# A change to a kernel

A Trainium2 kernel in raw Bass. Each change is traced through the code before it is run; then its result is given, and at the end why.

## The inputs

From the reference program:

~~~python
kernel_name = 'mk_cond_resid_d2_seqx_r4_b7c9f4'
_drawn_inputs = setup_inputs
def setup_inputs(seed: int=0):
    np.random.seed(seed)
    _w = jnp.asarray
    def _rec_inputs():
        import jax
        import jax.numpy as jnp
        _rk = jax.random.key(seed)
        x = -0.000125 + 0.9999 * jax.random.normal(jax.random.fold_in(_rk, 1), (32, 256, 256), jnp.float32)
        _lenS = 256 - jax.random.randint(jax.random.fold_in(_rk, 7), (32,), 0, max(1, 256 // 4) + 1, jnp.int32)
        _lenS2 = 256 - jax.random.randint(jax.random.fold_in(_rk, 8), (32,), 0, max(1, 256 // 4) + 1, jnp.int32)
        cond_1024 = 0.00782532 + 1.00527 * jax.random.normal(jax.random.fold_in(_rk, 11), (32, 256), jnp.float32)
        return (x, cond_1024)
    x, cond_1024 = _rec_inputs()
    def _L0_cond_setup():
        import jax, jax.numpy as jnp
        import numpy as np
        INV_SQRT2 = 0.7071067811865476
        key = jax.random.key(seed)
        k1, k2, k3, k4 = jax.random.split(key, 4)
        B, N, d = (8, 1024, 256)
        scale = 1.0 / np.sqrt(d)
        return {'v': jax.random.normal(k1, (B, N, d), dtype=jnp.float32), 'q_pool': jax.random.normal(k2, (B, d), dtype=jnp.float32), 'W1': jax.random.normal(k3, (d, d), dtype=jnp.float32) * scale, 'b1': jnp.zeros((d,), dtype=jnp.float32), 'W2': jax.random.normal(k4, (d, d), dtype=jnp.float32) * scale, 'b2': jnp.zeros((d,), dtype=jnp.float32)}
    _L0_cond_all = _L0_cond_setup()
    _L0_cond_in = {k: v for k, v in _L0_cond_all.items() if k in ('W1', 'b1', 'W2', 'b2')}
    del _L0_cond_all
    def _L1_cond_setup():
        import jax, jax.numpy as jnp
        import numpy as np
        N, T, D, H = (64, 128, 256, 256)
        key = jax.random.key(seed)
        k1, k2, k3, k4 = jax.random.split(key, 4)
        x = jax.random.normal(k1, (N, T, D), dtype=jnp.float32)
        h0 = jax.random.normal(k2, (N, H), dtype=jnp.float32)
        Wx = jax.random.normal(k3, (D, H), dtype=jnp.float32) / np.sqrt(D)
        Wh = jax.random.normal(k4, (H, H), dtype=jnp.float32) / np.sqrt(H)
        b = jnp.zeros((H,), dtype=jnp.float32)
        return {'x': x, 'h0': h0, 'Wx': Wx, 'Wh': Wh, 'b': b}
    _L1_cond_all = _L1_cond_setup()
    _L1_cond_in = {k: v for k, v in _L1_cond_all.items() if k in ('Wx', 'Wh', 'b')}
    del _L1_cond_all
    return {'x': x, 'cond_1024': cond_1024, 'L0_cond_W1': _L0_cond_in['W1'], 'L0_cond_b1': _L0_cond_in['b1'], 'L0_cond_W2': _L0_cond_in['W2'], 'L0_cond_b2': _L0_cond_in['b2'], 'L1_cond_Wx': _L1_cond_in['Wx'], 'L1_cond_Wh': _L1_cond_in['Wh'], 'L1_cond_b': _L1_cond_in['b']}
def setup_inputs(seed=0):
    import zlib
    import numpy as np
    out = dict(_drawn_inputs(seed))
    spreads = {'L0_cond_b1': (0.0, 0.8), 'L0_cond_b2': (0.0, 0.8), 'L1_cond_b': (0.0, 0.475)}
    factors = {}
    for name, (base, spread) in spreads.items():
        noise = np.random.default_rng([zlib.crc32(name.encode()), seed]).standard_normal(out[name].shape)
        drawn = base * np.exp(spread * noise) if base else spread * noise
        out[name] = jnp.asarray(drawn.astype(out[name].dtype))
    for name, factor in factors.items():
        out[name] = (out[name] * factor).astype(out[name].dtype)
    return out
~~~

## The kernel

This version passes the check below.

~~~python
from contextlib import ExitStack
import concourse.bass as bass
from concourse import mybir
F32 = mybir.dt.float32
BF16 = mybir.dt.bfloat16
F16 = mybir.dt.float16
ALU = mybir.AluOpType
ACT = mybir.ActivationFunctionType
AX = mybir.AxisListType.X
P = 128
DMA = 16
I32 = mybir.dt.int32
EXPONENT = 0x7F000000
def build(nc, x, w1_cond, w2, wx, wh, b_rows, out):
    CHUNKS, HALVES, N = x.shape[1:]
    D = HALVES * P
    B = w1_cond.shape[2] - D - 2
    CS = N // B
    T = CHUNKS * CS
    assert (B, D, T, CS) == (32, 256, 256, 16)
    BLOCKS = [(0, 0), (0, 1), (1, 1), (1, 0)]
    SPLIT = 3 * P
    with ExitStack() as ctx:
        def sb(name, shape, dt=F32):
            return ctx.enter_context(nc.sbuf_tensor(name, shape, dt))
        def sem(name):
            return ctx.enter_context(nc.semaphore(name))
        w1_t = sb("w1_t", [P, HALVES, D + B + 2])
        w2_t = sb("w2_t", [P, HALVES, D])
        wx_sb = sb("wx_sb", [P, HALVES, D])
        wh_floor = sb("wh_floor", [P, 1 + HALVES * D])
        wh_sb = wh_floor[:, 1:]
        half_b = sb("half_b", [P, HALVES, 2])
        ones = sb("ones", [P, P], BF16)
        small = sb("small", [P, P], BF16)
        largest = sb("largest", [P, 1])
        scale_t = sb("scale_t", [P, 1])
        unscale = sb("unscale", [P, 1])
        wh_a = sb("wh_a", [P, SPLIT], F16)
        wh_b = sb("wh_b", [P, SPLIT], F16)
        wh_last = sb("wh_last", [P, P])
        h0 = sb("h0", [P, HALVES, B])
        scales = sb("scales", [P, 256], BF16)
        gate_consts = sb("gate_consts", [P, 2])
        gate_terms = sb("gate_terms", [P, 2])
        b_parts = sb("b_parts", [P, D])
        z = sb("z", [P, HALVES, B])
        tanh_z = sb("tanh_z", [P, HALVES, B])
        silu2 = sb("silu2", [P, HALVES, B])
        g_t = sb("g_t", [P, HALVES, B])
        x1 = sb("x1", [P, CHUNKS, HALVES, N])
        h_t = sb("h_t", [P, CHUNKS, HALVES, N])
        h1 = sb("h1", [P, 2, HALVES, B], F16)
        h2 = sb("h2", [P, 2, HALVES, B], F16)
        banks = [[ctx.enter_context(nc.psum_tensor(f"banks_{s}{e}", [P, HALVES, 512], F32)) for e in range(2)]
                 for s in range(2)]
        bank = [[[b[:, m, :] for m in range(HALVES)] for b in slot] for slot in banks]
        pre = [[[b[:, 0:N // 2].rearrange("p (s b) -> p s b", b=B) for b in parity] for parity in slot]
               for slot in bank]
        scale_ps = bank[1][1][1][:, 256:257]
        COPIES = 4
        z_ps = [[bank[1][0][m][:, 256 + layer * P:256 + (layer + 1) * P].rearrange("p (n b) -> p n b", b=B)
                 for m in range(HALVES)] for layer in range(2)]
        b_loaded = sem("b_loaded")
        w1_loaded = [sem(f"w1_loaded_{k}") for k in range(HALVES)]
        w2_loaded = sem("w2_loaded")
        wx_loaded = sem("wx_loaded")
        wh_loaded = sem("wh_loaded")
        x_first_loaded = sem("x_first_loaded")
        x_loaded = [sem(f"x_loaded_{c}") for c in range(CHUNKS)]
        ones_ready = sem("ones_ready")
        half_b_ready = sem("half_b_ready")
        b_cleared = sem("b_cleared")
        b_ready = sem("b_ready")
        floor_ready = sem("floor_ready")
        small_ready = sem("small_ready")
        consts_ready = sem("consts_ready")
        largest_ready = sem("largest_ready")
        scale_product = sem("scale_product")
        unscale_ready = sem("unscale_ready")
        scale_ready = sem("scale_ready")
        h0_ready = sem("h0_ready")
        scales_ready = sem("scales_ready")
        terms_ready = sem("terms_ready")
        wh_a_ready = sem("wh_a_ready")
        wh_b_ready = sem("wh_b_ready")
        wh_last_ready = sem("wh_last_ready")
        z1_product = sem("z1_product")
        z2_product = sem("z2_product")
        z_ready = sem("z_ready")
        tanh_z1_ready = sem("tanh_z1_ready")
        tanh_z2_ready = sem("tanh_z2_ready")
        silu_ready = sem("silu_ready")
        g_ready = sem("g_ready")
        x1_ready = sem("x1_ready")
        pre_ready = [sem(f"pre_ready_{m}") for m in range(HALVES)]
        h1_ready = [sem(f"h1_ready_{m}") for m in range(HALVES)]
        h_ready = sem("h_ready")
        h2_ready = [sem(f"h2_ready_{m}") for m in range(HALVES)]
        out_ready = sem("out_ready")
        out_stored = sem("out_stored")
        STORES = [(c, 0, CS, (c + 1) * CS // 2) for c in range(CHUNKS - 1)]
        STORES += [(CHUNKS - 1, 0, 8, T // 2 - 4), (CHUNKS - 1, 8, 4, T // 2 - 2), (CHUNKS - 1, 12, 2, T // 2 - 1),
                   (CHUNKS - 1, 14, 2, T // 2)]
        FIRST = N // 2
        BIAS_AT = {7: (0, 0), 8: (0, 1), 11: (1, 0), 12: (1, 1)}
        def high_half(tile):
            return tile.bitcast(BF16).rearrange("p (n two) -> p n two", two=2)[:, :, 1]
        block = ctx.enter_context(nc.Block())
        @block.sync
        def _(sp):
            sp.dma_start(w1_t[:, 0, :], w1_cond[:, 0, :]).then_inc(w1_loaded[0], DMA)
            sp.dma_start(wh_sb, wh).then_inc(wh_loaded, DMA)
            sp.dma_start(w2_t[:], w2).then_inc(w2_loaded, DMA)
            sp.dma_start(x1[:, 0, :, 0:FIRST], x[:, 0, :, 0:FIRST]).then_inc(x_first_loaded, DMA)
            sp.dma_start(wx_sb[:], wx).then_inc(wx_loaded, DMA)
            sp.dma_start(x1[:, 0, :, FIRST:N], x[:, 0, :, FIRST:N]).then_inc(x_loaded[0], DMA)
            sp.wait_ge(w2_loaded, DMA)
            sp.wait_ge(wx_loaded, DMA)
            for c in range(1, CHUNKS):
                sp.dma_start(x1[:, c, :, :], x[:, c, :, :]).then_inc(x_loaded[c], DMA)
            for c, first, steps, count in STORES:
                sp.wait_ge(out_ready, count)
                cols = slice(first * B, (first + steps) * B)
                sp.dma_start(out[:, c, :, cols], h_t[:, c, :, cols]).then_inc(out_stored, DMA)
            sp.wait_ge(out_stored, DMA * len(STORES))
        @block.gpsimd
        def _(pool):
            nc.gpsimd.memset(b_parts[:], 0.0).then_inc(b_cleared, 1)
        @block.scalar
        def _(act):
            act.dma_start(w1_t[:, 1, :], w1_cond[:, 1, :]).then_inc(w1_loaded[1], DMA)
            act.wait_ge(b_cleared, 1)
            act.dma_start(b_parts[32:97:32, :], b_rows).then_inc(b_loaded, DMA)
            act.wait_ge(half_b_ready, 1)
            for m in range(HALVES):
                act.wait_ge(z1_product, m + 1)
                nc.scalar.activation(tanh_z[:, m, :], z_ps[0][m][:, 0, :], ACT.Tanh, bias=half_b[:, m, 0:1],
                                     scale=0.5).then_inc(tanh_z1_ready, 1)
                nc.scalar.activation(z[:, m, :], z_ps[0][m][:, 0, :], ACT.Identity, bias=w1_t[:, m, D + B:D + B + 1])\
                    .then_inc(z_ready, 1)
            act.wait_ge(unscale_ready, 1)
            unscale_reg = act.alloc_register("unscale_reg")
            act.reg_load(unscale_reg, unscale[0:1, 0:1].bitcast(I32))
            for m in range(HALVES):
                act.wait_ge(z2_product, m + 1)
                nc.scalar.activation(tanh_z[:, m, :], z_ps[1][m][:, 0, :], ACT.Tanh, bias=half_b[:, m, 1:2],
                                     scale=0.25).then_inc(tanh_z2_ready, 1)
            for t in range(T):
                c, s = t // CS, t % CS
                z_t = banks[c % 2][s % 2][:, :, s // 2 * B:(s // 2 + 1) * B]
                act.wait_ge(pre_ready[0], t + 1)
                if t < T - 1:
                    nc.scalar.activation(h1[:, t % 2, 0, :], z_t[:, 0, :], ACT.Tanh, scale=unscale_reg).then_inc(h1_ready[0], 1)
                act.wait_ge(pre_ready[1], t + 1)
                nc.scalar.activation(h_t[:, c, :, s * B:(s + 1) * B], z_t, ACT.Tanh,
                                     scale=unscale_reg).then_inc(h_ready, 1)
                if t < T - 1:
                    nc.scalar.activation(h1[:, t % 2, 1, :], z_t[:, 1, :], ACT.Tanh, scale=unscale_reg).then_inc(h1_ready[1], 1)
        @block.tensor
        def _(pe):
            def warm_up(n, into):
                for _ in range(n):
                    nc.tensor.matmul(into[:, 256:256 + P], ones[:], ones[:], start=True, stop=True)
            def gate_layer(layer, w_t, operand, product, loaded):
                for m in range(HALVES):
                    for k in range(HALVES):
                        if m == 0 and loaded:
                            pe.wait_ge(loaded[k], DMA)
                        done = nc.tensor.matmul(z_ps[layer][m], w_t[:, k, m * P:(m + 1) * P],
                                                operand[:, k, :].unsqueeze(1).to_broadcast([P, COPIES, B]),
                                                start=(k == 0), stop=(k == HALVES - 1))
                    done.then_inc(product, 1)
            def lay_bias(c, e, m, opens=True):
                nc.tensor.matmul(pre[c % 2][e][m], high_half(b_parts[:, m * P:(m + 1) * P]), scales[:],
                                 start=opens, stop=False, skip_group_check=True)
            def lay_input(i):
                c, part = i // 16, i // 8 % 2
                e, k, m = (i % 2, i // 4 % 2, i // 2 % 2) if part else (i // 4 % 2, i // 2 % 2, i % 2)
                steps = slice(part * CS // 4, (part + 1) * CS // 4)
                moving = x1[:, c, k, :].rearrange("p (s e b) -> p s e b", e=2, b=B)[:, steps, e, :]
                return nc.tensor.matmul(pre[c % 2][e][m][:, steps, :], wx_sb[:, k, m * P:(m + 1) * P], moving,
                                        start=False, stop=False, skip_group_check=True)
            def block_of(weights, k, m):
                at = BLOCKS.index((k, m)) * P
                return weights[:, at:at + P]
            def recur(t, m, weights, h_part, start=False, stop=False):
                s = t % CS
                return nc.tensor.matmul(pre[t // CS % 2][s % 2][m][:, s // 2, :], weights, h_part,
                                        start=start, stop=stop, skip_group_check=True)
            pe.wait_ge(ones_ready, 1)
            warm_up(23, bank[1][1][0])
            gate_layer(0, w1_t, w1_t[:, :, D:D + B], z1_product, w1_loaded)
            pe.wait_ge(small_ready, 1)
            pe.wait_ge(largest_ready, 1)
            nc.tensor.matmul(scale_ps, small[:], high_half(largest[:]), start=True, stop=True).then_inc(scale_product, 1)
            warm_up(8, bank[1][1][0])
            pe.wait_ge(w2_loaded, DMA)
            pe.wait_ge(silu_ready, 1)
            gate_layer(1, w2_t, silu2, z2_product, None)
            pe.wait_ge(wh_loaded, DMA)
            pe.wait_ge(h0_ready, 1)
            for m in range(HALVES):
                for k in range(HALVES):
                    recur(0, m, block_of(wh_sb, k, m), h0[:, k, :], start=(k == 0))
            pe.wait_ge(scales_ready, 2)
            pe.wait_ge(b_ready, 2)
            lay_bias(0, 0, 0, opens=False)
            lay_bias(0, 0, 1, opens=False)
            lay_bias(0, 1, 0)
            lay_bias(0, 1, 1)
            pe.wait_ge(wx_loaded, DMA)
            for m in range(HALVES):
                for k in range(HALVES):
                    pe.wait_ge(x1_ready, k + 1)
                    done = lay_input(2 * k + m)
                done.then_inc(pre_ready[m], 1)
            def fill(t):
                c, s = t // CS + 1, t % CS
                if c < CHUNKS and s in BIAS_AT:
                    lay_bias(c, *BIAS_AT[s])
                if t == 0:
                    for i in range(4, 8):
                        pe.wait_ge(x1_ready, i // 2 + 1)
                        lay_input(i)
                elif t + 7 < CHUNKS * CS:
                    i = t + 7
                    pe.wait_ge(x1_ready, (i // 4 * 2 + i % 2 if i // 8 % 2 else i // 2) + 1)
                    lay_input(i)
                if t >= T - 7:
                    warm_up(4, bank[0][0][0])
            for t in range(T):
                if t > 0:
                    h1_last, h2_last = h1[:, (t - 1) % 2, :, :], h2[:, (t - 1) % 2, :, :]
                    h_last = h_t[:, (t - 1) // CS, 1, (t - 1) % CS * B:((t - 1) % CS + 1) * B]
                    pe.wait_ge(h1_ready[0], t)
                    if t == 1:
                        pe.wait_ge(wh_a_ready, 1)
                        pe.wait_ge(wh_b_ready, 1)
                        pe.wait_ge(wh_last_ready, 1)
                    for m in range(HALVES):
                        for weights in (wh_a, wh_b):
                            recur(t, m, block_of(weights, 0, m), h1_last[:, 0, :])
                    pe.wait_ge(h_ready, t)
                    recur(t, 0, wh_last[:], h_last)
                    pe.wait_ge(h2_ready[0], t)
                    recur(t, 0, block_of(wh_a, 0, 0), h2_last[:, 0, :], stop=True).then_inc(pre_ready[0], 1)
                    recur(t, 1, block_of(wh_a, 0, 1), h2_last[:, 0, :])
                    pe.wait_ge(h1_ready[1], t)
                    for weights in (wh_a, wh_b):
                        recur(t, 1, block_of(weights, 1, 1), h1_last[:, 1, :])
                    pe.wait_ge(h2_ready[1], t)
                    recur(t, 1, block_of(wh_a, 1, 1), h2_last[:, 1, :], stop=True).then_inc(pre_ready[1], 1)
                fill(t)
        @block.vector
        def _(dve):
            def scale(p):
                c, part = p // 8, p // 4 % 2
                e, k = (p % 2, p // 2 % 2) if part else (p // 2 % 2, p % 2)
                if p == 0:
                    dve.wait_ge(x_first_loaded, DMA)
                if p % 8 == (0 if c else 4):
                    dve.wait_ge(x_loaded[c], DMA)
                steps = slice(part * CS // 4, (part + 1) * CS // 4)
                cols = x1[:, c, k, :].rearrange("p (s e b) -> p s e b", e=2, b=B)[:, steps, e, :]
                nc.vector.tensor_tensor(cols, cols, g_t[:, k, :].unsqueeze(1).to_broadcast([P, CS // 4, B]), ALU.mult)\
                    .then_inc(x1_ready, 1)
            def add_out(t):
                c, cols = t // CS, slice(t % CS * B, (t % CS + 2) * B)
                nc.vector.scalar_tensor_tensor(out=h_t[:, c, :, cols], in0=x1[:, c, :, cols], scalar=unscale[:],
                                               in1=h_t[:, c, :, cols], op0=ALU.mult, op1=ALU.add)\
                    .then_inc(out_ready, 1)
            nc.vector.memset(ones[:], 1.0).then_inc(ones_ready, 1)
            nc.vector.memset(small[:], 2.0 ** -12).then_inc(small_ready, 1)
            nc.vector.memset(wh_floor[:, 0:1], 2.0 ** -27).then_inc(floor_ready, 1)
            nc.vector.memset(gate_consts[:, 0:1], 0.5).then_inc(consts_ready, 1)
            nc.vector.memset(gate_consts[:, 1:2], 2.5).then_inc(consts_ready, 1)
            for k in range(HALVES):
                dve.wait_ge(w1_loaded[k], DMA)
            nc.vector.tensor_scalar(half_b[:], w1_t[:, :, D + B:], 0.5, None, ALU.mult).then_inc(half_b_ready, 1)
            dve.wait_ge(b_loaded, DMA)
            nc.vector.tensor_tensor(b_parts[64:97, :], b_parts[64:97, :], high_half(b_parts[64:97, :]), ALU.subtract)\
                .then_inc(b_ready, 1)
            dve.wait_ge(b_ready, 1)
            nc.vector.tensor_tensor(b_parts[96:97, :], b_parts[96:97, :], high_half(b_parts[96:97, :]), ALU.subtract)\
                .then_inc(b_ready, 1)
            dve.wait_ge(floor_ready, 1)
            dve.wait_ge(wh_loaded, DMA)
            nc.vector.tensor_reduce(largest[:], wh_floor[:, 0:1 + SPLIT], AX, ALU.max, apply_absolute_value=True)\
                .then_inc(largest_ready, 1)
            dve.wait_ge(z_ready, HALVES)
            dve.wait_ge(tanh_z1_ready, HALVES)
            nc.vector.scalar_tensor_tensor(out=silu2[:], in0=tanh_z[:], scalar=1.0, in1=z[:],
                                           op0=ALU.add, op1=ALU.mult).then_inc(silu_ready, 1)
            dve.wait_ge(scale_product, 1)
            nc.vector.tensor_scalar(unscale[:].bitcast(I32), scale_ps.bitcast(I32), EXPONENT, None,
                                    ALU.bitwise_and).then_inc(unscale_ready, 1)
            nc.vector.tensor_scalar(scale_t[:].bitcast(I32), scale_ps.bitcast(I32), EXPONENT, EXPONENT,
                                    ALU.bitwise_and, ALU.bitwise_xor).then_inc(scale_ready, 1)
            dve.wait_ge(scale_ready, 1)
            nc.vector.tensor_scalar(h0[:], w1_t[:, :, D:D + B], scale_t[:], None, ALU.mult).then_inc(h0_ready, 1)
            nc.vector.tensor_scalar(scales[:, 0:P], ones[:], scale_t[:], None, ALU.mult).then_inc(scales_ready, 1)
            nc.vector.tensor_scalar(scales[:, P:], ones[:], scale_t[:], None, ALU.mult).then_inc(scales_ready, 1)
            dve.wait_ge(consts_ready, 2)
            nc.vector.tensor_scalar(gate_terms[:], gate_consts[:], scale_t[:], None, ALU.mult).then_inc(terms_ready, 1)
            nc.vector.tensor_scalar(wh_a[:], wh_sb[:, 0:SPLIT], scale_t[:], None, ALU.mult).then_inc(wh_a_ready, 1)
            dve.wait_ge(terms_ready, 1)
            dve.wait_ge(tanh_z2_ready, HALVES)
            nc.vector.tensor_scalar(g_t[:], tanh_z[:], gate_terms[:, 0:1], gate_terms[:, 1:2], ALU.mult, ALU.add)\
                .then_inc(g_ready, 1)
            dve.wait_ge(g_ready, 1)
            for p in range(4):
                scale(p)
            nc.vector.tensor_scalar(wh_last[:], wh_sb[:, SPLIT:], scale_t[:], None, ALU.mult).then_inc(wh_last_ready, 1)
            dve.wait_ge(wh_a_ready, 1)
            nc.vector.scalar_tensor_tensor(out=wh_b[:], in0=wh_sb[:, 0:SPLIT], scalar=scale_t[:], in1=wh_a[:],
                                           op0=ALU.mult, op1=ALU.subtract).then_inc(wh_b_ready, 1)
            scale(4)
            for t in range(T):
                c, s = t // CS, t % CS
                cols = slice(s * B, (s + 1) * B)
                for m in range(HALVES if t < T - 1 else 0):
                    dve.wait_ge(h1_ready[1] if m else h_ready, t + 1)
                    nc.vector.tensor_tensor(h2[:, t % 2, m, :], h_t[:, c, m, cols], h1[:, t % 2, m, :],
                                            ALU.subtract).then_inc(h2_ready[m], 1)
                if t == 0:
                    scale(5)
                elif t % 2 == 1 and (t + 11) // 2 < 8 * CHUNKS:
                    scale((t + 11) // 2)
                elif t % 2 == 0:
                    add_out(t - 2)
            dve.wait_ge(h2_ready[1], T - 1)
            dve.wait_ge(h_ready, T)
            add_out(T - 2)
def kernel(**inputs):
    import numpy as np
    import concourse.bacc as bacc
    from concourse.bass_utils import run_bass_kernel_spmd
    def halves_apart(a):
        return np.asarray(a).reshape(2, P, -1).transpose(1, 0, 2)
    steps, features = inputs["x"].shape[1:]
    x = np.transpose(inputs["x"], (2, 1, 0)).reshape(2, P, steps // 16, -1)
    gate_b = np.stack([inputs["L0_cond_b1"], inputs["L0_cond_b2"]], axis=1)
    w1_cond = np.concatenate([np.transpose(inputs["L0_cond_W1"]), np.transpose(inputs["cond_1024"]), gate_b], axis=1)
    b = np.asarray(inputs["L1_cond_b"])
    wh = np.asarray(inputs["L1_cond_Wh"]).reshape(2, P, 2, P)
    laid = {
        "x": x.transpose(1, 2, 0, 3),
        "w1_cond": halves_apart(w1_cond),
        "w2": halves_apart(np.transpose(inputs["L0_cond_W2"])),
        "wx": halves_apart(inputs["L1_cond_Wx"]),
        "wh": np.concatenate([wh[0, :, 0], wh[0, :, 1], wh[1, :, 1], wh[1, :, 0]], axis=1),
        "b_rows": np.stack([b, b, b]),
    }
    nc = bacc.Bacc("TRN2", target_bir_lowering=False, num_devices=1)
    arrays, args = {}, []
    for name, a in laid.items():
        a = np.ascontiguousarray(a)
        arrays[f"in_{name}"] = a
        args.append(nc.dram_tensor(f"in_{name}", a.shape, mybir.dt.from_np(a.dtype), kind="ExternalInput").ap())
    args.append(nc.dram_tensor("out_dram", laid["x"].shape, F32, kind="ExternalOutput").ap())
    build(nc, *args)
    r = run_bass_kernel_spmd(nc, [arrays], core_ids=[0])
    made = r.results[0]["out_dram"].transpose(2, 0, 1, 3).reshape(features, steps, -1)
    return np.ascontiguousarray(np.transpose(made, (2, 1, 0)))
~~~

## The check

Each version is built for the chip and then run in the instruction-level simulator with its race detector on. The run must end, and the outputs must be finite and agree with the reference within bounds. A version can fail by a data race, a semaphore race, a deadlock, NaN or inf, wrong values, a read of memory that it has not written, or a refusal by the build. The simulator fills memory that was never written with NaN and refuses most reads of bytes that still belong to an earlier tile. The race detector takes semaphore waits and drains, with what follows from them, as order. Queue order serves between TensorE's matmuls and transposes, except in the row-tile case below; on another engine it does not order a compute instruction's write after an earlier compute instruction's read, whatever the distance. It also counts as data races, when nothing orders them, two engines on one PSUM bank and 32-partition quadrant, reads included; two matmuls from different row tiles of one tiling mode into one bank and quadrant; and two Pool instructions in which different Q7 cores both read or both write the same 16 partitions, the cores being counted from each operand's start partition. A wait on an engine's compute instruction covers its earlier compute instructions. Most reads of SBUF or PSUM bytes last written under another tensor's name are refused, padding included.

## Change 1, to the kernel above

~~~diff
--- before.py
+++ after.py
@@ -45,7 +45,9 @@
         gate_terms = sb("gate_terms", [P, 2])
         b_parts = sb("b_parts", [P, D])
         z = sb("z", [P, HALVES, B])
+        table_t = sb("table_t", [P, 1])
         tanh_z = sb("tanh_z", [P, HALVES, B])
+        tanh_z2 = sb("tanh_z2", [P, HALVES, B])
         silu2 = sb("silu2", [P, HALVES, B])
         g_t = sb("g_t", [P, HALVES, B])
         x1 = sb("x1", [P, CHUNKS, HALVES, N])
@@ -59,8 +61,8 @@
                for slot in bank]
         scale_ps = bank[1][1][1][:, 256:257]
         COPIES = 4
-        z_ps = [[bank[1][0][m][:, 256 + layer * P:256 + (layer + 1) * P].rearrange("p (n b) -> p n b", b=B)
-                 for m in range(HALVES)] for layer in range(2)]
+        z_ps = [[bank[1 - layer][layer][m][:, 256:256 + P].rearrange("p (n b) -> p n b", b=B) for m in range(HALVES)]
+                for layer in range(2)]
         b_loaded = sem("b_loaded")
         w1_loaded = [sem(f"w1_loaded_{k}") for k in range(HALVES)]
         w2_loaded = sem("w2_loaded")
@@ -101,7 +103,7 @@
         out_stored = sem("out_stored")
         STORES = [(c, 0, CS, (c + 1) * CS // 2) for c in range(CHUNKS - 1)]
         STORES += [(CHUNKS - 1, 0, 8, T // 2 - 4), (CHUNKS - 1, 8, 4, T // 2 - 2), (CHUNKS - 1, 12, 2, T // 2 - 1),
-                   (CHUNKS - 1, 14, 2, T // 2)]
+                   (CHUNKS - 1, 14, 1, T // 2), (CHUNKS - 1, 15, 1, T // 2 + 1)]
         FIRST = N // 2
         BIAS_AT = {7: (0, 0), 8: (0, 1), 11: (1, 0), 12: (1, 1)}
         def high_half(tile):
@@ -132,6 +134,8 @@
             act.dma_start(w1_t[:, 1, :], w1_cond[:, 1, :]).then_inc(w1_loaded[1], DMA)
             act.wait_ge(b_cleared, 1)
             act.dma_start(b_parts[32:97:32, :], b_rows).then_inc(b_loaded, DMA)
+            act.wait_ge(consts_ready, 2)
+            nc.scalar.activation(table_t[:], gate_consts[:, 0:1], ACT.Tanh)
             act.wait_ge(half_b_ready, 1)
             for m in range(HALVES):
                 act.wait_ge(z1_product, m + 1)
@@ -144,8 +148,12 @@
             act.reg_load(unscale_reg, unscale[0:1, 0:1].bitcast(I32))
             for m in range(HALVES):
                 act.wait_ge(z2_product, m + 1)
-                nc.scalar.activation(tanh_z[:, m, :], z_ps[1][m][:, 0, :], ACT.Tanh, bias=half_b[:, m, 1:2],
+                nc.scalar.activation(tanh_z2[:, m, :], z_ps[1][m][:, 0, :], ACT.Tanh, bias=half_b[:, m, 1:2],
                                      scale=0.25).then_inc(tanh_z2_ready, 1)
+            act.wait_ge(wh_loaded, DMA)
+            act.wait_ge(scale_ready, 1)
+            nc.scalar.activation(wh_a[:], wh_sb[:, 0:SPLIT], ACT.Copy, scale=scale_t[:]).then_inc(wh_a_ready, 1)
+            nc.scalar.activation(wh_last[:], wh_sb[:, SPLIT:], ACT.Copy, scale=scale_t[:]).then_inc(wh_last_ready, 1)
             for t in range(T):
                 c, s = t // CS, t % CS
                 z_t = banks[c % 2][s % 2][:, :, s // 2 * B:(s // 2 + 1) * B]
@@ -162,15 +170,10 @@
             def warm_up(n, into):
                 for _ in range(n):
                     nc.tensor.matmul(into[:, 256:256 + P], ones[:], ones[:], start=True, stop=True)
-            def gate_layer(layer, w_t, operand, product, loaded):
-                for m in range(HALVES):
-                    for k in range(HALVES):
-                        if m == 0 and loaded:
-                            pe.wait_ge(loaded[k], DMA)
-                        done = nc.tensor.matmul(z_ps[layer][m], w_t[:, k, m * P:(m + 1) * P],
-                                                operand[:, k, :].unsqueeze(1).to_broadcast([P, COPIES, B]),
-                                                start=(k == 0), stop=(k == HALVES - 1))
-                    done.then_inc(product, 1)
+            def gate_pass(layer, k, m, w_t, operand, copies=COPIES):
+                return nc.tensor.matmul(z_ps[layer][m][:, 0:copies, :], w_t[:, k, m * P:(m + 1) * P],
+                                        operand[:, k, :].unsqueeze(1).to_broadcast([P, copies, B]),
+                                        start=(k == 0), stop=(k == HALVES - 1), skip_group_check=True)
             def lay_bias(c, e, m, opens=True):
                 nc.tensor.matmul(pre[c % 2][e][m], high_half(b_parts[:, m * P:(m + 1) * P]), scales[:],
                                  start=opens, stop=False, skip_group_check=True)
@@ -190,14 +193,24 @@
                                         start=start, stop=stop, skip_group_check=True)
             pe.wait_ge(ones_ready, 1)
             warm_up(23, bank[1][1][0])
-            gate_layer(0, w1_t, w1_t[:, :, D:D + B], z1_product, w1_loaded)
-            pe.wait_ge(small_ready, 1)
-            pe.wait_ge(largest_ready, 1)
-            nc.tensor.matmul(scale_ps, small[:], high_half(largest[:]), start=True, stop=True).then_inc(scale_product, 1)
-            warm_up(8, bank[1][1][0])
+            for m in range(HALVES):
+                for k in range(HALVES):
+                    if m == 0:
+                        pe.wait_ge(w1_loaded[k], DMA)
+                    done = gate_pass(0, k, m, w1_t, w1_t[:, :, D:D + B])
+                done.then_inc(z1_product, 1)
             pe.wait_ge(w2_loaded, DMA)
-            pe.wait_ge(silu_ready, 1)
-            gate_layer(1, w2_t, silu2, z2_product, None)
+            for k in range(HALVES):
+                pe.wait_ge(silu_ready, k + 1)
+                for m in range(HALVES):
+                    done = gate_pass(1, k, m, w2_t, silu2, copies=1 if k else COPIES)
+                    if k == HALVES - 1:
+                        done.then_inc(z2_product, 1)
+                if k == 0:
+                    pe.wait_ge(small_ready, 1)
+                    pe.wait_ge(largest_ready, 1)
+                    nc.tensor.matmul(scale_ps, small[:], high_half(largest[:]), start=True, stop=True)\
+                        .then_inc(scale_product, 1)
             pe.wait_ge(wh_loaded, DMA)
             pe.wait_ge(h0_ready, 1)
             for m in range(HALVES):
@@ -207,14 +220,14 @@
             pe.wait_ge(b_ready, 2)
             lay_bias(0, 0, 0, opens=False)
             lay_bias(0, 0, 1, opens=False)
-            lay_bias(0, 1, 0)
-            lay_bias(0, 1, 1)
             pe.wait_ge(wx_loaded, DMA)
             for m in range(HALVES):
                 for k in range(HALVES):
                     pe.wait_ge(x1_ready, k + 1)
                     done = lay_input(2 * k + m)
                 done.then_inc(pre_ready[m], 1)
+            lay_bias(0, 1, 0)
+            lay_bias(0, 1, 1)
             def fill(t):
                 c, s = t // CS + 1, t % CS
                 if c < CHUNKS and s in BIAS_AT:
@@ -265,8 +278,8 @@
                 cols = x1[:, c, k, :].rearrange("p (s e b) -> p s e b", e=2, b=B)[:, steps, e, :]
                 nc.vector.tensor_tensor(cols, cols, g_t[:, k, :].unsqueeze(1).to_broadcast([P, CS // 4, B]), ALU.mult)\
                     .then_inc(x1_ready, 1)
-            def add_out(t):
-                c, cols = t // CS, slice(t % CS * B, (t % CS + 2) * B)
+            def add_out(t, steps=2):
+                c, cols = t // CS, slice(t % CS * B, (t % CS + steps) * B)
                 nc.vector.scalar_tensor_tensor(out=h_t[:, c, :, cols], in0=x1[:, c, :, cols], scalar=unscale[:],
                                                in1=h_t[:, c, :, cols], op0=ALU.mult, op1=ALU.add)\
                     .then_inc(out_ready, 1)
@@ -284,34 +297,37 @@
             dve.wait_ge(b_ready, 1)
             nc.vector.tensor_tensor(b_parts[96:97, :], b_parts[96:97, :], high_half(b_parts[96:97, :]), ALU.subtract)\
                 .then_inc(b_ready, 1)
+            def silu(m):
+                dve.wait_ge(z_ready, m + 1)
+                dve.wait_ge(tanh_z1_ready, m + 1)
+                nc.vector.scalar_tensor_tensor(out=silu2[:, m, :], in0=tanh_z[:, m, :], scalar=1.0, in1=z[:, m, :],
+                                               op0=ALU.add, op1=ALU.mult).then_inc(silu_ready, 1)
+            silu(0)
             dve.wait_ge(floor_ready, 1)
             dve.wait_ge(wh_loaded, DMA)
             nc.vector.tensor_reduce(largest[:], wh_floor[:, 0:1 + SPLIT], AX, ALU.max, apply_absolute_value=True)\
                 .then_inc(largest_ready, 1)
-            dve.wait_ge(z_ready, HALVES)
-            dve.wait_ge(tanh_z1_ready, HALVES)
-            nc.vector.scalar_tensor_tensor(out=silu2[:], in0=tanh_z[:], scalar=1.0, in1=z[:],
-                                           op0=ALU.add, op1=ALU.mult).then_inc(silu_ready, 1)
+            silu(1)
             dve.wait_ge(scale_product, 1)
+            nc.vector.tensor_scalar(scale_t[:].bitcast(I32), scale_ps.bitcast(I32), EXPONENT, EXPONENT,
+                                    ALU.bitwise_and, ALU.bitwise_xor).then_inc(scale_ready, 1)
             nc.vector.tensor_scalar(unscale[:].bitcast(I32), scale_ps.bitcast(I32), EXPONENT, None,
                                     ALU.bitwise_and).then_inc(unscale_ready, 1)
-            nc.vector.tensor_scalar(scale_t[:].bitcast(I32), scale_ps.bitcast(I32), EXPONENT, EXPONENT,
-                                    ALU.bitwise_and, ALU.bitwise_xor).then_inc(scale_ready, 1)
             dve.wait_ge(scale_ready, 1)
             nc.vector.tensor_scalar(h0[:], w1_t[:, :, D:D + B], scale_t[:], None, ALU.mult).then_inc(h0_ready, 1)
+            dve.wait_ge(consts_ready, 2)
+            nc.vector.tensor_scalar(gate_terms[:], gate_consts[:], scale_t[:], None, ALU.mult).then_inc(terms_ready, 1)
             nc.vector.tensor_scalar(scales[:, 0:P], ones[:], scale_t[:], None, ALU.mult).then_inc(scales_ready, 1)
             nc.vector.tensor_scalar(scales[:, P:], ones[:], scale_t[:], None, ALU.mult).then_inc(scales_ready, 1)
-            dve.wait_ge(consts_ready, 2)
-            nc.vector.tensor_scalar(gate_terms[:], gate_consts[:], scale_t[:], None, ALU.mult).then_inc(terms_ready, 1)
-            nc.vector.tensor_scalar(wh_a[:], wh_sb[:, 0:SPLIT], scale_t[:], None, ALU.mult).then_inc(wh_a_ready, 1)
             dve.wait_ge(terms_ready, 1)
-            dve.wait_ge(tanh_z2_ready, HALVES)
-            nc.vector.tensor_scalar(g_t[:], tanh_z[:], gate_terms[:, 0:1], gate_terms[:, 1:2], ALU.mult, ALU.add)\
-                .then_inc(g_ready, 1)
-            dve.wait_ge(g_ready, 1)
-            for p in range(4):
-                scale(p)
-            nc.vector.tensor_scalar(wh_last[:], wh_sb[:, SPLIT:], scale_t[:], None, ALU.mult).then_inc(wh_last_ready, 1)
+            for m in range(HALVES):
+                dve.wait_ge(tanh_z2_ready, m + 1)
+                nc.vector.tensor_scalar(g_t[:, m, :], tanh_z2[:, m, :], gate_terms[:, 0:1], gate_terms[:, 1:2],
+                                        ALU.mult, ALU.add).then_inc(g_ready, 1)
+                dve.wait_ge(g_ready, m + 1)
+                scale(m)
+            scale(2)
+            scale(3)
             dve.wait_ge(wh_a_ready, 1)
             nc.vector.scalar_tensor_tensor(out=wh_b[:], in0=wh_sb[:, 0:SPLIT], scalar=scale_t[:], in1=wh_a[:],
                                            op0=ALU.mult, op1=ALU.subtract).then_inc(wh_b_ready, 1)
@@ -330,8 +346,9 @@
                 elif t % 2 == 0:
                     add_out(t - 2)
             dve.wait_ge(h2_ready[1], T - 1)
+            add_out(T - 2, steps=1)
             dve.wait_ge(h_ready, T)
-            add_out(T - 2)
+            add_out(T - 1, steps=1)
 def kernel(**inputs):
     import numpy as np
     import concourse.bacc as bacc
~~~

### Trace

1. Hunks in order.
   - New SBUF tensors `table_t` [P,1] and `tanh_z2` [P,2,32].
   - `z_ps`: layer 0 at `bank[1][0][m]`, layer 1 at `bank[0][1][m]`, both columns 256:384.
   - `STORES`: the last entry is split into steps 14 and 15, counts 128 and 129.
   - ACT: a Tanh into `table_t`; layer 2's tanh goes to `tanh_z2`; `wh_a` and `wh_last` are made here with `ACT.Copy`.
   - PE: `gate_pass` replaces `gate_layer`; layer 1 runs k-outer, with the scale matmul between its two k passes; `warm_up(8, ...)` is gone; `lay_bias(0, 1, m)` moves after the first four `lay_input`.
   - DVE: `add_out(t, steps=2)`; `silu(m)` per half; `scale_t` before `unscale`; gate per half; the `wh_a` and `wh_last` writes go.
   - DVE tail: `add_out(T - 2, steps=1)` before `dve.wait_ge(h_ready, T)`, then `add_out(T - 1, steps=1)`.

2. New SBUF names. `table_t` is written once and never read; its input `gate_consts[:, 0:1]` follows `act.wait_ge(consts_ready, 2)`, which needs both memsets. `tanh_z2[:, m, :]` is written by ACT and read by DVE after `dve.wait_ge(tanh_z2_ready, m + 1)`. Growth is about 260 bytes per partition. Both close.

3. PSUM layout. Each `banks_se` is [P,2,512] fp32, so each `bank[s][e][m]` is one 2 KiB bank. Could PE's layer 1 in `bank[0][1][m]` collide with ACT? For m=0, ACT waits `z2_product` 1, incremented on the k=1 pass of m=0. PE then writes `bank[0][1][1]`, a different bank. For m=1 it waits for 2. While ACT reads layer 0 in `bank[1][0][m]`, PE writes the other half's bank, then `bank[0][1]` and `scale_ps` in `bank[1][1][1]`. No shared bank.

4. Accumulation in layer 1. k=0 opens each bank with `start=True` over 4 copies, 128 columns. k=1 uses `copies=1`, `start=False`, so it adds into columns 256:288. The scale matmul between them opens `bank[1][1][1]`, so by the Trainium skill's PSUM page its clear stays in that bank and leaves the partial sums' bits set. ACT reads only `[:, 0, :]`, the complete copy.

5. Moved `lay_bias(0, 1, m)`. It opens `bank[0][1][m]`, which ACT reads for `tanh_z2`. Is that read finished? Before it, PE passed `pe.wait_ge(x1_ready, 2)`. The second increment is `scale(1)`, issued after the m=1 gate, which follows `dve.wait_ge(tanh_z2_ready, 2)`. So both ACT reads are over. The first four `lay_input` have i=0..3, giving e=0, so they never touch `bank[0][1]`; i=4..7 come in `fill(0)`, after the bias. Closed.

6. Deadlock among the reordered waits. PE: `silu_ready` 1, the k=0 passes, `largest_ready`, the scale matmul, `silu_ready` 2. DVE: `silu(0)`, the reduce, `silu(1)`, then `scale_product`. `silu(0)` needs `z_ready` 1 and `tanh_z1_ready` 1, given by ACT after `z1_product` 1. ACT's earlier waits (`b_cleared`, `consts_ready`, `half_b_ready`) come from Pool and from DVE instructions before DVE's `b_loaded` wait or `silu(0)`. No cycle.

7. Scale order. `scale_t` is now first and DVE waits `scale_ready` before using it. `unscale` follows; ACT waits `unscale_ready` before `reg_load`. Does DVE's `add_out` read `unscale` after its write? Its first use follows `h_ready` waits, ACT passed `unscale_ready` before those, so it is ordered.

8. ACT's `wh_a` and `wh_last`. Inputs: `act.wait_ge(wh_loaded, DMA)` and `act.wait_ge(scale_ready, 1)`. The Trainium skill's ScalarE page allows a [128,1] pointer scale and puts copy in every table set, so the Tanh set stays active. The scale is a power of two, so the product is exact before the fp16 cast and matches the earlier `tensor_scalar`. PE waits `wh_a_ready` and `wh_last_ready` at t=1; DVE waits `wh_a_ready` before `wh_b`. Whether the builder takes a pointer scale with `Copy` is not shown by a printed line, but nothing speaks against it.

9. Gate per half. `g_ready` m+1 precedes `scale(m)`; p=0 has k=0 and p=1 has k=1, so each reads the half of `g_t` already waited for. p=2 and p=3 reuse them. `gate_terms` follows `consts_ready` 2 and is waited for by `terms_ready`. Closed.

10. Output counts. The loop's `add_out(t - 2)` runs for t=2,4,...,254: 127 increments, steps 0 to 253. The tail adds 128 and 129. The stores of chunk 15 wait for 124, 126, 127, 128 and 129, matching steps 0-7, 8-11, 12-13, 14 and 15. `len(STORES)` is 20 and the final wait scales with it.

11. Tail `add_out(T - 2, steps=1)`: it rewrites `h_t[:, 15, :, 448:480]`, step 254, in place. Who else uses those bytes? ACT wrote them at t=254, giving `h_ready` 255, which DVE waited for at loop t=254. DVE's own h2 reads are covered by `dve.wait_ge(h2_ready[1], T - 1)`. PE at t=255 reads half 1 of them: `h_last = h_t[:, (t - 1) // CS, 1, ...]` in `recur(t, 0, wh_last[:], h_last)`, after `pe.wait_ge(h_ready, 255)`.

12. Does any DVE wait follow that PE read? DVE's last waits before the write:
   - `h_ready` 255: ACT at t=254, after `pre_ready` 255, which is PE's recurrence of t=254.
   - `h1_ready[1]` 255: also ACT at t=254, the same PE step.
   - `h2_ready[1]` 255: DVE's own instruction.

   At t=255 the inner loop has range 0, so no wait is made, and t is odd with (255+11)//2 = 133 ≥ 128, so nothing is issued. The first wait implying PE's t=255 matmuls is `dve.wait_ge(h_ready, T)`, now placed after this write. PE's own waits on h2 make PE follow DVE, not the reverse.

13. Is the loop's usual `add_out` in the same position? At t=254 it rewrites steps 252 and 253. PE read step 253 in its t=254 recurrence, and `h1_ready[1]` 255 comes after `pre_ready[1]` 255, the end of that recurrence. So that case is ordered. The old tail, after `h_ready` 256, was ordered likewise. Only the new step-254 write has PE's read open against it.

14. `add_out(T - 1, steps=1)` follows `h_ready` 256; no matmul reads step 255. Closed.

15. Weighing. The setup changes are ordered: the riskiest, `lay_bias(0, 1, m)` on the gate's bank, closes on `x1_ready` 2. The tail does not close. PE's read of `h_t` half 1, columns 448:480, and DVE's write of the same SBUF bytes have no semaphore path either way from read to write. This holds on every schedule in the detector's sense of order, even if the matmul usually reads first. A build refusal of the `Copy` with a pointer scale is a small remaining possibility. The forecast is a data race at the end of the recurrence.

Verdict before the run: it fails with a data race (chance of passing: 4 in 100).

### Result

The version failed with a data race.

~~~text
RaceCondition: Single-core race (core 0)
WRITE(h_t) without proper synchronization with prior op READ(h_t) which is PE instruction #2925, but this WRITE is only synchronized with PE instructions through #2916.
Prior Instruction I-5891 :  PE Matmult wait:S[h_ready]>=255 out=[dt.float32@banks_11_set+224:[[1024, 128], [1, 32]]] in=[dt.float32@h_t_set+16320:[[16384, 128], [1, 32]], dt.float32@wh_last_set:[[128, 128], [1, 128]]] start_tensor_calc=False stop_tensor_calc=False tile_size=(128, 128) tile_position=(0, 0) 
Current Instruction I-7238 : DVE TensorScalarPtr wait:S[h2_ready_1]>=255 out=[dt.float32@h_t_set+15808:[[16384, 128], [512, 2], [1, 32]]] in=[dt.float32@x1_set+15808:[[16384, 128], [512, 2], [1, 32]], dt.float32@unscale_set:[[1, 128], [1, 1]], dt.float32@h_t_set+15808:[[16384, 128], [512, 2], [1, 32]]] op0=AluOpType.mult reverse0=False op1=AluOpType.add reverse1=False apply_transpose=False is_tensor_scalar_addr=False is_scalar_tensor_tensor=True is_tensor_tensor_scan=False negate_second_output=False  update:S[out_ready]++1
~~~

## Trying a fix

Steps 11 and 12 found it: I-5891, PE #2925, is the `wh_last` matmul at t=255, and I-7238 is `add_out(T - 2, steps=1)`, ordered only through #2916. DVE needs a wait counting #2926, whose increment makes `pre_ready[0]` 256.

~~~diff
--- before.py
+++ after.py
@@ -347,4 +347,5 @@
                     add_out(t - 2)
             dve.wait_ge(h2_ready[1], T - 1)
+            dve.wait_ge(pre_ready[0], T)
             add_out(T - 2, steps=1)
             dve.wait_ge(h_ready, T)
~~~

`pre_ready[0]` gets one increment before the loop and one in each of t=1 to 255, so T is its last value, and that matmul follows the `h_last` read. It needs `h2_ready[0]` 255, which DVE issued earlier, so no cycle arises. No later increment exists. Step 254 is still finished ahead of `h_ready` T. The last `add_out` is the only later DVE instruction, on separate columns, so a hidden second fault seems unlikely. Chance of passing: 95 in 100.

The patched version passed the check.

The run confirms that the added wait cures the race in the simulator; the patched version was not run on a chip. The wait falls on the first PE increment after the read, so no narrower printed one would serve. It gives up the overlap of step 254's write with the first-half matmuls of t=255, and keeps the write ahead of `dve.wait_ge(h_ready, T)` in DVE's program. The word "finished" in the try says too much: the write is only issued before that wait, and nothing makes it complete before ACT gives `h_ready` 256. The loop's `add_out` calls need no mending. No hunk was tested alone.

## Why change 1 failed

The rule that decides the case is that an in-place overwrite needs a semaphore path from each read on another engine. It comes from the check and the message; the Trainium skill's overview calls unsynced access to the same memory a real hazard. In the base kernel the single `add_out(T - 2)` stood behind `h_ready` 256, which ACT gives after `pre_ready` 256, hence after PE's read.

On a chip nothing orders the pair either, so step 255 could take output values instead of state; harm there was not run.

The trace in hindsight. Step 12 decided it, with the read and the write named by step 11; both steps hold.

The runs settle the build doubt of steps 8 and 15: `Copy` with a pointer scale was accepted. The patched version keeps the set-up changes, so steps 3 to 10 met no objection in the simulator.

To carry over. When an in-place rewrite of a recurrent state is moved ahead of a wait, list every engine that may still read the old bytes, the next step's readers included, and find a wait that follows each read.
